# A change to a kernel

A Trainium2 kernel in raw Bass. Each change is traced through the code before it is run; then its result is given, and at the end why.

## The inputs

The reference program's inputs, by name, type and shape:

~~~text
x: float32 [8, 128, 256]
ctx_2048: float32 [8, 128, 256]
L0_attn_Wq: float32 [2048, 256]
L0_attn_Wk: float32 [512, 256]
L0_attn_Wv: float32 [512, 256]
L0_attn_Wo: float32 [256, 2048]
L0_xattn_ssm_kernel: float32 [16, 256]
L0_xattn_D: float32 [16]
L0_ffn_W_gate: float32 [16, 256]
L0_ffn_W_qkv: float32 [768, 256]
~~~

## The kernel

This version passes the check below. Parts that the changes do not touch are left out, as marked.

~~~python
import concourse.bass as bass
from concourse import mybir
from contextlib import ExitStack
FP32 = mybir.dt.float32
BF16 = mybir.dt.bfloat16
FP32R = mybir.dt.float32r
ALU = mybir.AluOpType
ACT = mybir.ActivationFunctionType
AX = mybir.AxisListType
P = 128
NB = 8
D = 256
C = D // P
NG = 4
HG = 4
NH = NG * HG
# ... lines 17 to 48 left out
ITEMS = [ROPED_ITEMS + [f"C{n}" for n in convs] + ["V"] for convs in CONVS_OF]
ITEMS_BEFORE = [sum(len(own) for own in ITEMS[:u]) for u in range(len(ITEMS) + 1)]
ROPED = ["K", "Q0", "Q1", "Q2", "Q3"]
def decoder_kernel(nc, xt_d, x_d, wqkv_d, wo_d, toep_d, dcoef_d, ctx_d, wf_d, cos_d, sin_d, ident_d,
                   anti_d, causal_d, ties_d, out_d):
    ctx = ExitStack()
    with ctx:
        def sb(name, shape, dt=FP32):
            return ctx.enter_context(nc.sbuf_tensor(name, shape, dt))
        def sem(name):
            return ctx.enter_context(nc.semaphore(name))
        x_raw = sb("x_raw", [P, C, TOK])
        x_hi = sb("x_hi", [P, NS, C, TOK], FP32R)
        x_lo = sb("x_lo", [P, NS, C, TOK], FP32R)
        x = sb("x", [P, NB, D])
        w_raw = sb("w_raw", [P, C, 6 * P])
        w_hi = sb("w_hi", [P, C, 6 * P], FP32R)
        w_lo = sb("w_lo", [P, C, 6 * P], FP32R)
        wo_raw = sb("wo_raw", [P, HG, D])
        wo_hi = sb("wo_hi", [P, 2, HG, D], FP32R)
        wo_lo = sb("wo_lo", [P, 2, HG, D], FP32R)
        toep = sb("toep", [P, 2, 2, D])
        dcoef = sb("dcoef", [P, XH])
        ctxT = sb("ctxT", [P, C, XH * NB, HD])
        kv = sb("kv", [P, 2, C, 2 * NB, NPAIR])
        y36 = sb("y36", [P, NB, C, XH, NPAIR])
        cos = sb("cos", [P, P])
        sin = sb("sin", [P, P])
        ident = sb("ident", [P, P])
        anti = sb("anti", [P, P])
        identb = sb("identb", [P, P], BF16)
        causal_raw = sb("causal_raw", [P, P])
        causal = sb("causal", [P, P], BF16)
        filler = sb("filler", [P, P], BF16)
        ties = sb("ties", [P, FH])
        q_rope = sb("q_rope", [P, 2, HG, TOK])
        k_rope = sb("k_rope", [P, 2, TOK])
        vT = sb("vT", [P, TOK])
        v_hi = sb("v_hi", [P, 2, TOK], FP32R)
        v_lo = sb("v_lo", [P, 2, TOK], FP32R)
        v_last = sb("v_last", [P, TOK])
        rot = sb("rot", [P, 2, TOK])
        t_cos = sb("t_cos", [P, 2, TOK])
        t_sin = sb("t_sin", [P, 2, TOK])
        neg_max = sb("neg_max", [P, 2, HG])
        fneg_max = sb("fneg_max", [P, FC, HG])
        den = sb("den", [P, 2, HG])
        rden = sb("rden", [P, 2, HG])
        prob = sb("prob", [P, 2, HG * P])
        probT = sb("probT", [P, 2, HG * P])
        probT_hi = sb("probT_hi", [P, 2, HG * P], FP32R)
        probT_lo = sb("probT_lo", [P, 2, HG * P], FP32R)
        head_hi = sb("head_hi", [P, 2, HG * P], FP32R)
        head_lo = sb("head_lo", [P, 2, HG * P], FP32R)
        stats = sb("stats", [P, BH, 6])
        mean_var1 = sb("mean_var1", [P, NB, 2])
        rstd1 = sb("rstd1", [P, NB])
        stats_of = [sb(f"stats{n}", [P, 6]) for n in (2, 3)]
        mean_var_of = [sb(f"mean_var{n}", [P, 2]) for n in (2, 3)]
        var_eps1 = sb("var_eps1", [P, NB])
# ... lines 109 to 114 stand in the diff
            q_rope[:, 0, :, :].rearrange("p h t -> p (h t)"))]
        kblock = w_raw[:, :, D:2 * D]
        wf = sb("wf", [P, C, 3 * D + FH])
        qmix = sb("qmix", [P, 2, D])
        mixT = t_cos[:, :, 0:D]
        x2T = k_rope[:, :, 0:D]
        qf = w_raw[:, :, 0:D].rearrange("p j (n t) -> p j n t", t=P)
        gate = sb("gate", [P, FH])
        gexp = sb("gexp", [P, FH])
        gneg = sb("gneg", [P, 1])
        gsum = sb("gsum", [P, 1])
        gprob = sb("gprob", [P, 1])
        gscore = sb("gscore", [P, FH])
        gbest = sb("gbest", [P, 1])
        chosen = sb("chosen", [P, FH])
        kv_masked = x_raw[:, 0, :].rearrange("p (n d h) -> p n d h", n=2, h=FH)
        kv_shared = sb("kv_shared", [P, 2, FD])
        krep = sb("krep", [P, 2 * (P + FD)])
        vext = sb("vext", [P, NB, YW])
        yT = vT[:, :]
        last_yT = t_sin[:, 0, :]
        last_yden = sb("last_yden", [P, FH])
        yden = sb("yden", [P, FH])
        ynorm = [own.rearrange("p (h d) -> p h d", d=FD) for own in (x_raw[:, 1, 0:D], x_raw[:, 1, D:2 * D])]
        bank = [ctx.enter_context(nc.psum_tensor(f"bank{i}", [P, 512], FP32)) for i in range(8)]
        proj_bank = [bank[0], bank[1]]
        score_bank = [bank[2], bank[3]]
        probT_bank, headT_bank = bank[4], bank[5]
        acc_bank = [bank[6], bank[7]]
        front_bank = dict(zip(FRONT, [bank[0], bank[1], bank[6], bank[7], bank[4], bank[0]]))
        first_conv_bank = acc_bank[1]
        first_x1_bank = acc_bank[1]
        fscore_bank = [bank[4], bank[5], bank[3]]
        fprobT_bank = bank[2]
        mix_bank, tf_bank, kvf_bank, y_bank = bank[0], bank[1], bank[6], bank[7]
        filler_bank = bank[3]
        LAST_B = NB - 1
        PART = ((0, FC - 1), (FC - 1, FC))
        last_yT_bank = [mix_bank, y_bank]
        last_y_bank = [tf_bank, fprobT_bank]
        def turn_bank(b, c):
            return tf_bank if b == LAST_B and c % 2 else fprobT_bank
        in_xt = sem("in_xt")
        x_hi_done = sem("x_hi_done")
        x_lo_done = sem("x_lo_done")
        w_hi_done = sem("w_hi_done")
        x_hi_first = sem("x_hi_first")
        x_lo_first = sem("x_lo_first")
        w_hi_first = sem("w_hi_first")
        w_lo_first = sem("w_lo_first")
        w_hi_second = sem("w_hi_second")
        first_conv_done = sem("first_conv_done")
        w_lo_done = sem("w_lo_done")
        wo_hi_done = sem("wo_hi_done")
        wo_lo_done = sem("wo_lo_done")
        in_x_first = [sem(f"in_x_first{c}") for c in range(C)]
        in_w_first = sem("in_w_first")
        in_w_second = sem("in_w_second")
        in_w = sem("in_w")
        in_wo = sem("in_wo")
# ... lines 175 to 182 left out
        const_set = sem("const_set")
# ... lines 184 to 198 left out
        exp_done = sem("exp_done")
        rden_done = sem("rden_done")
        norm_done = sem("norm_done")
        pt_done = sem("pt_done")
        pthi_done = sem("pthi_done")
        ptcopy_done = sem("ptcopy_done")
        pv_done = sem("pv_done")
# ... lines 206 to 287 left out
        def _(sp):
# ... lines 289 to 297 left out
            def load_wo(g):
                sp.wait_ge(wo_lo_done, g)
                sp.dma_start(wo_raw[:, :, :], wo_d[:, HG * g:HG * g + HG, :]).then_inc(in_wo, 16)
# ... lines 301 to 315 left out
            sp.dma_start(wo_raw[:, :, :], wo_d[:, 0:HG, :]).then_inc(in_wo, 16)
# ... lines 317 to 339 left out
        def _(pe):
# ... lines 341 to 373 left out
            def scores(u, k):
# ... lines 375 to 377 left out
                if isinstance(u, int) and 4 * u + k < 2:
                    pass
                else:
                    pe.wait_ge(exp_done, 4 * u + k - 1)
                for h in range(HG):
                    last = pe.matmul(score_bank[k % 2][:, h * P:(h + 1) * P],
                                     q_rope[:, j, h, k * P:(k + 1) * P],
                                     k_rope[:, j, k * P:(k + 1) * P], start=True, stop=True)
                last.then_inc(scores_done, 1)
            def keep_busy(n):
                pe.wait_ge(filler_set, 1)
                for _ in range(n):
                    pe.matmul(filler_bank[:, :].rearrange("p (h k) -> p h k", k=P), filler[:, :],
                              filler[:, :].unsqueeze(1).to_broadcast([P, 4, P]), start=True, stop=True)
            def front_project(name):
                if name == "K":
                    pe.wait_ge(w_hi_first, 1)
                if name == "Q0":
                    pe.wait_ge(w_hi_second, 1)
                if name == "V":
                    pe.wait_ge(cos_done, 1)
                if name == "Q2":
                    pe.wait_ge(w_lo_done, 2)
                project(0, name, front_bank[name], front=True)
            def front_scores(k, heads):
                for h in heads:
                    if k == 0 and h == 0:
                        pe.wait_ge(rope_done, 1)
                    if k == 0:
                        pe.wait_ge(cos_done, h + 2)
                        pe.wait_ge(sin_done, h + 2)
                    for part in range(2):
                        last = pe.matmul(score_bank[k][:, h * P:(h + 1) * P],
                                         q_rope[:, part, h, k * P:(k + 1) * P],
                                         k_rope[:, 0, k * P:(k + 1) * P], start=(part == 0), stop=(part == 1))
                if heads[-1] == HG - 1:
                    last.then_inc(scores_done, 1)
            def bank_free(u, i):
                if i >= 2:
                    name, un = ITEMS[u][i - 2], u + 1
                elif u == 0:
                    name, un = ["Q0", "V"][i], 0
                else:
                    name, un = ITEMS[u - 1][len(ITEMS[u - 1]) - 2 + i], u
                if name == "V":
                    pe.wait_ge(v_done, un + 1)
                elif name[0] == "C":
                    pe.wait_ge(conv_done, int(name[1:]) + 1)
                else:
                    pe.wait_ge(cos_done, rope_count(un, name))
            def item(u, name):
                bank_free(u, ITEMS[u].index(name))
                if name[0] == "C":
                    conv(int(name[1:]), item_bank(u, name))
                else:
                    if name == "K" and u == 0:
                        pe.wait_ge(x_lo_done, 1)
                    if name in ("K", "Q2") and u in W_FIRST_IN:
                        pe.wait_ge(w_lo_done, 2 * W_FIRST_IN[u] + (1 if name == "K" else 2))
                    project(HALF_OF[u + 1], name, item_bank(u, name))
            def turn(u, k):
                t = 4 * u + k
                pe.wait_ge(norm_done, t + 1)
                if k:
                    pe.wait_ge(ptcopy_done, t)
                for h in range(HG):
                    last = pe.transpose(probT_bank[:, h * P:(h + 1) * P],
                                        prob[:, k % 2, h * P:(h + 1) * P], ident[:, :])
                last.then_inc(pt_done, 1)
            def values(u, k):
                j = u % 2
                t = 4 * u + k
                if k == 0:
                    pe.wait_ge(v_done, u + 1)
                if k:
                    pe.wait_ge(head_lo_done, t)
                own = slice(k * P, (k + 1) * P)
                if u == UNITS - 1:
                    pe.wait_ge(ptcopy_done, t + 1)
                    pe.matmul(headT_bank[:, :], v_last[:, own], probT[:, k % 2, :],
                              start=True, stop=True).then_inc(pv_done, 1)
                    return
                pe.wait_ge(pthi_done, t + 1)
                pe.matmul(headT_bank[:, :], v_hi[:, j, own], probT_hi[:, k % 2, :],
                          start=True, stop=False)
                pe.matmul(headT_bank[:, :], v_lo[:, j, own], probT_hi[:, k % 2, :],
                          start=False, stop=False)
                pe.wait_ge(ptcopy_done, t + 1)
                pe.matmul(headT_bank[:, :], v_hi[:, j, own], probT_lo[:, k % 2, :],
                          start=False, stop=True).then_inc(pv_done, 1)
            def output(u, k):
                g = GROUP_OF[u]
                t = 4 * u + k
                if k == 0:
                    pe.wait_ge(wo_lo_done, g + 1)
                if u == 0 and k == 2:
                    pe.wait_ge(conv_done, 1)
                if u == UNITS - 2 and k == 2:
                    pe.wait_ge(qmix_done, 2)
                pe.wait_ge(head_lo_done, t + 1)
                for h in range(HG):
                    for n, (hp, wp) in enumerate(((head_hi, wo_hi), (head_hi, wo_lo),
                                                  (head_lo, wo_hi))):
                        last = pe.matmul(acc_bank[k // 2][:, (k % 2) * D:(k % 2 + 1) * D],
                                         hp[:, k % 2, h * P:(h + 1) * P], wp[:, g % 2, h, :],
                                         start=(h + n == 0), stop=(h == HG - 1 and n == 2))
                last.then_inc(wo_done, 1)
            def mix_bank_free(kind, b):
                at = MIX_ORDER.index((kind, b))
                if at == 0:
                    pe.wait_ge(cos_done, len(ROPED) * UNITS)
                    return
                before, of = MIX_ORDER[at - 1]
                if before == "x1":
                    pe.wait_ge(qmix_done, of + 1)
                elif before == "mix":
                    pe.wait_ge(ln2[0], of + 1)
                else:
                    pe.wait_ge(x2copy_done, of + 1)
            def x1_turn(b):
                pe.wait_ge(ln1[4], b + 1)
                if b == 1:
                    pe.wait_ge(qmix_done, 1)
                if b >= 2:
                    mix_bank_free("x1", b)
                for c in range(C):
                    at = c * P if b >= 2 else b * D + c * P
# ... lines 505 to 556 left out
            def fscores(b, pair):
# ... lines 558 to 562 left out
                if b == 0 and pair == 1:
                    pe.wait_ge(exp_done, 4 * UNITS)
# ... lines 565 to 642 left out
            front_scores(0, range(3, HG))
            front_scores(1, range(HG))
# ... lines 645 to 1005 left out
        def _(act):
# ... lines 1007 to 1057 left out
            def exps(u, k):
# ... lines 1059 to 1062 left out
                for h in range(HG):
                    last = act.activation(prob[:, k % 2, h * P:(h + 1) * P],
                                          score_bank[k % 2][:, h * P:(h + 1) * P], ACT.Exp,
                                          bias=neg_max[:, k % 2, h:h + 1],
                                          accum_out=den[:, k % 2, h:h + 1])
                last.then_inc(exp_done, 1)
# ... lines 1069 to 1118 left out
            def values_in(b):
                act.wait_ge(shared_done, b + 1)
                act.wait_ge(gprob_done, b + 1)
                act.wait_ge(const_set, 1)
# ... lines 1123 to 1430 left out
            fprob_copy(4, 3)
            gate_copy(6)
            fexps(5, 1)
            gate_exp(6)
            yT_copy(4)
            fprob_copy(5, 0)
            fexps(5, 2)
            query_copy(6)
            fprob_copy(5, 1)
            values_in(6)
            key_copy(6)
            x2_copy(7)
            fprob_copy(5, 2)
            fexps(5, 3)
            fexps(6, 0)
            gate_copy(7)
            fprob_copy(5, 3)
            fexps(6, 1)
            gate_exp(7)
            fprob_copy(6, 0)
            fexps(6, 2)
            query_copy(7)
            yT_copy(5)
            key_copy(7)
            fprob_copy(6, 1)
            fexps(6, 3)
            values_in(7)
            fprob_copy(6, 2)
            fexps(7, 0)
            fprob_copy(6, 3)
            fexps(7, 1)
            yT_copy(6)
            fprob_copy(7, 0)
            fprob_copy(7, 1)
            fexps(7, 2)
            fexps(7, 3)
            fprob_copy(7, 2)
            last_yT_copy(0)
            last_yT_copy(1)
        @block.vector
        def _(dve):
            def take_cos(u_next, j_next, name, bank_in):
                r, par = rope_count(u_next, name), rope_parity(j_next, name)
                dve.wait_ge(rot_done, r)
                if not (isinstance(r, int) and r <= 2):
                    dve.wait_ge(rope_done, r - 2)
                dve.tensor_tensor(t_cos[:, par, :].rearrange("p (b t) -> p b t", b=BH),
                                  bank_in[:, :].rearrange("p (b t) -> p b t", b=BH),
                                  cos[:, :].unsqueeze(1).to_broadcast([P, BH, P]),
                                  ALU.mult).then_inc(cos_done, 1)
            def add_sin(u_next, j_next, name):
                r, par = rope_count(u_next, name), rope_parity(j_next, name)
                if name == "K":
                    dst = k_rope[:, j_next % 2, :]
                else:
                    dst = q_rope[:, j_next % 2, int(name[1]), :]
                dve.wait_ge(cos_done, r)
                dve.wait_ge(sin_done, r)
                dve.tensor_tensor(dst, t_cos[:, par, :], t_sin[:, par, :], ALU.add
                                  ).then_inc(rope_done, 1)
# ... lines 1491 to 1496 stand in the diff
            def split_lo(lo, raw, hi, hi_ready, count, done):
                dve.wait_ge(hi_ready, count)
                dve.tensor_tensor(lo, raw, hi.bitcast(FP32), ALU.subtract).then_inc(done, 1)
            def split_w(n, part):
                cols = slice(part * 3 * P if n + part else P, (part + 1) * 3 * P)
                ready, count = (w_hi_done, 2 * n + part) if n + part else (w_hi_second, 1)
                split_lo(w_lo[:, :, cols], w_raw[:, :, cols], w_hi[:, :, cols], ready, count, w_lo_done)
            def add_skip(n):
                j = n % 2
                if n == 0:
                    dve.wait_ge(in_skip, 32)
                dve.wait_ge(in_toep[j], 8 * (n - j) + 16)
                for hh in range(2):
                    last = dve.scalar_tensor_tensor(toep[:, j, hh, 0:P], anti[:, :],
                                                    dcoef[:, 2 * n + hh:2 * n + hh + 1],
                                                    toep[:, j, hh, 0:P], ALU.mult, ALU.add)
                last.then_inc(toep_done, 1)
            def first_w_high():
                dve.wait_ge(in_w_first, 16)
                dve.tensor_copy(w_hi[:, :, 0:P], w_raw[:, :, 0:P]).then_inc(w_hi_first, 1)
            def first_w_low():
                split_lo(w_lo[:, :, 0:P], w_raw[:, :, 0:P], w_hi[:, :, 0:P], w_hi_first, 1, w_lo_first)
            def split_x_first(c):
                split_lo(x_lo[:, 0, c, :], x_raw[:, c, :], x_hi[:, 0, c, :], x_hi_first, c + 1, x_lo_first)
            def split_x(half):
                split_lo(x_lo[:, half, :, :], x_raw[:, :, :], x_hi[:, half, :, :], x_hi_done, 1, x_lo_done)
            def front_cos(name):
                dve.wait_ge(rot_done, rope_count(0, name))
                dve.tensor_tensor(q_rope[:, 0, int(name[1]), :].rearrange("p (b t) -> p b t", b=BH),
                                  front_bank[name][:, :].rearrange("p (b t) -> p b t", b=BH),
                                  cos[:, :].unsqueeze(1).to_broadcast([P, BH, P]),
                                  ALU.mult).then_inc(cos_done, 1)
            def front_add():
                dve.wait_ge(scores_done, 2)
                dve.wait_ge(cos_done, len(ROPED))
                dve.wait_ge(sin_done, len(ROPED))
                late = slice(2 * P, TOK)
                dve.tensor_tensor(q_rope[:, 0, :, late], q_rope[:, 0, :, late], q_rope[:, 1, :, late],
                                  ALU.add).then_inc(rope_done, HG)
            def front_cos_K():
                dve.wait_ge(in_trig, 32)
                take_cos(0, 0, "K", front_bank["K"])
            def front_add_K():
                add_sin(0, 0, "K")
            def row_max(u, k):
                t = 4 * u + k
                dve.wait_ge(scores_done, t + 1)
# ... lines 1544 to 1553 stand in the diff
                dve.wait_ge(v_hi_done, u_next + 1)
                dve.tensor_tensor(v_lo[:, j_next, :], bank_in[:, :], v_hi[:, j_next, :].bitcast(FP32),
                                  ALU.subtract).then_inc(v_done, 1)
            def accumulate(u, a):
                dve.wait_ge(wo_done, 4 * u + 2 * a + 2)
                if a == 0:
                    dve.wait_ge(in_x, 16)
                first = HALF_OF[u] * BH + 2 * a
                own = x[:, first:first + 2, :]
                dve.tensor_tensor(own, acc_bank[a][:, :].rearrange("p (b n) -> p b n", b=2), own,
                                  ALU.add).then_inc(acc_done, 1)
            def cos_item(u, name):
                take_cos(u + 1, u + 1, name, item_bank(u, name))
            def add_item(u, name):
                add_sin(u + 1, u + 1, name)
            def prob_copy(u, k):
                t = 4 * u + k
                dve.wait_ge(pt_done, t + 1)
                two_back(dve, pv_done, u, k)
                dve.tensor_copy(probT[:, k % 2, :], probT_bank[:, :]).then_inc(ptcopy_done, 1)
            def prob_low(u, k):
                t = 4 * u + k
                dve.wait_ge(pthi_done, t + 1)
                two_back(dve, pv_done, u, k)
                dve.tensor_tensor(probT_lo[:, k % 2, :], probT_bank[:, :],
                                  probT_hi[:, k % 2, :].bitcast(FP32), ALU.subtract
                                  ).then_inc(ptcopy_done, 1)
            def head_low(u, k):
                t = 4 * u + k
                dve.wait_ge(head_hi_done, t + 1)
                dve.tensor_tensor(head_lo[:, k % 2, :], headT_bank[:, :],
                                  head_hi[:, k % 2, :].bitcast(FP32), ALU.subtract
                                  ).then_inc(head_lo_done, 1)
            def first_stats(s):
                dve.wait_ge(acc_done, 2 * HALF_ENDS[s] + 2)
                for i in range(BH):
                    last = dve.bn_stats(stats[:, i, :], x[:, s * BH + i, :])
                last.then_inc(ln1[0], 1)
                dve.wait_ge(ln1[0], s + 1)
                for i in range(BH):
                    last = dve.bn_aggr(mean_var1[:, s * BH + i, :], stats[:, i, :])
                last.then_inc(ln1[1], 1)
                dve.wait_ge(ln1[1], s + 1)
                dve.tensor_scalar(var_eps1[:, s * BH:(s + 1) * BH], mean_var1[:, s * BH:(s + 1) * BH, 1],
                                  EPS, None, ALU.add).then_inc(ln1[2], 1)
            def first_apply(b):
                dve.wait_ge(ln1[3], b // BH + 1 if isinstance(b, int) else NS)
                dve.tensor_scalar(x[:, b, :], x[:, b, :], mean_var1[:, b, 0:1], rstd1[:, bass.ds(b, 1)],
                                  ALU.subtract, ALU.mult).then_inc(ln1[4], 1)
            def norm_stats(n, ln, b, src):
                if ln is ln3 and b == LAST_B:
                    dve.wait_ge(last_sum_done, 1)
                else:
                    dve.wait_ge(ln[0], b + 1)
                dve.bn_stats(stats_of[n][:, :], src).then_inc(ln[1], 1)
            def norm_aggr(n, ln, b):
                dve.wait_ge(ln[1], b + 1)
                dve.memset(carrier[:, n:n + 1], 0.0)
                dve.bn_aggr(mean_var_of[n][:, :], stats_of[n][:, :]).then_inc(ln[2], 1)
            def norm_eps(n, ln, b):
                dve.wait_ge(ln[2], b + 1)
# ... lines 1615 to 1657 left out
            def share(b):
# ... lines 1659 to 1666 left out
                dve.reciprocal(gprob[:, 0:1], gsum[:, 0:1]).then_inc(gprob_done, 1)
# ... lines 1668 to 1671 left out
                dve.tensor_copy(kz, kv_shared[:, 0, :].unsqueeze(1).unsqueeze(1).to_broadcast([P, 2, FC, FD])
                                ).then_inc(krep_done, 1)
            def frow_max(b, c):
                dve.wait_ge(fscores_done, 4 * b + c + 1)
                dve.tensor_reduce(fneg_max[:, c, :],
                                  fscore_bank[(4 * b + c) % 3][:, :].rearrange("p (h k) -> p h k", h=4),
                                  axis=AX.X, op=ALU.max, negate=True).then_inc(fmax_done, 1)
            y = kvf_bank[:, :].rearrange("p (h d) -> p h d", h=FH)
            def y_flat(b):
                return ynorm[b % 2][:, :, :].rearrange("p h d -> p (h d)")
            def y_invert(b):
                dve.wait_ge(y_done, b + 1)
                dve.reciprocal(yden[:, :], y[:, :, FD]).then_inc(yden_done, 1)
            def y_scale(b):
                dve.wait_ge(yden_done, b + 1)
                dve.tensor_tensor(ynorm[b % 2][:, :, :], y[:, :, 0:FD],
                                  yden[:, :].unsqueeze(2).to_broadcast([P, FH, FD]), ALU.mult
                                  ).then_inc(ynorm_done, 1)
            def last_scale(n):
                heads = slice(4 * PART[n][0], 4 * PART[n][1])
                wide = heads.stop - heads.start
                turned = last_y_bank[n][:, :].rearrange("p (h d) -> p h d", h=FH)[:, heads, :]
                own = ynorm[LAST_B % 2][:, heads, :]
                dve.wait_ge(last_y_done, n + 1)
                dve.reciprocal(last_yden[:, heads], turned[:, :, FD]).then_inc(last_yden_done, 1)
                dve.wait_ge(last_yden_done, n + 1)
                dve.tensor_tensor(own, turned[:, :, 0:FD],
                                  last_yden[:, heads].unsqueeze(2).to_broadcast([P, wide, FD]), ALU.mult
                                  ).then_inc(last_ynorm_done, 1)
                dve.wait_ge(last_ynorm_done, n + 1)
                last = dve.tensor_tensor(own, own, x[:, LAST_B, :].rearrange("p (h d) -> p h d", d=FD)[:, heads, :],
                                         ALU.add)
                if n == 1:
                    last.then_inc(last_sum_done, 1)
            def ffn_norm(b):
                n = 0 if b == LAST_B else 1
                norm_stats(n, ln3, b, y_flat(b))
                norm_aggr(n, ln3, b)
                norm_eps(n, ln3, b)
            def ffn_apply(b):
                norm_apply(0 if b == LAST_B else 1, ln3, b, y_flat(b), x[:, b, :])
            def last_turn_copy():
                dve.wait_ge(fpt_done, 4 * NB)
                dve.tensor_copy(probT[:, (FC - 1) % 2, :], turn_bank(LAST_B, FC - 1)[:, :]
                                ).then_inc(last_ptcopy_done, 1)
            set_constants()
            first_w_high()
            first_w_low()
            split_x_first(0)
            split_x_first(1)
            split_w(0, 0)
            split_w(0, 1)
            front_cos_K()
            front_add_K()
            front_cos("Q0")
            front_cos("Q1")
            front_cos("Q2")
            front_cos("Q3")
            split_x(1)
            row_max(0, 0)
# ... lines 1732 to 1740 stand in the diff
            prob_low(0, 0)
# ... lines 1742 to 1748 stand in the diff
            cos_item(0, "Q2")
# ... lines 1750 to 1756 stand in the diff
            head_low(0, 2)
            prob_low(0, 3)
            row_max(1, 0)
# ... lines 1760 to 1769 stand in the diff
            prob_low(1, 0)
            cos_item(1, "K")
            cos_item(1, "Q0")
            prob_low(1, 1)
            add_item(1, "K")
            cos_item(1, "Q1")
            head_low(1, 0)
            add_item(1, "Q0")
            add_item(1, "Q1")
            row_max(1, 2)
# ... lines 1780 to 1787 stand in the diff
            prob_low(1, 2)
            accumulate(0, 1)
            row_max(2, 0)
            row_max(2, 1)
# ... lines 1792 to 1798 stand in the diff
            add_item(2, "K")
            add_skip(3)
# ... lines 1801 to 1808 stand in the diff
            add_item(2, "Q1")
            head_low(2, 0)
            prob_low(2, 1)
            cos_item(2, "Q2")
            cos_item(2, "Q3")
            head_low(2, 1)
            add_item(2, "Q2")
# ... lines 1816 to 1825 stand in the diff
            row_max(3, 1)
            prob_low(2, 3)
            cos_item(3, "K")
            add_item(3, "K")
# ... lines 1830 to 1836 stand in the diff
            row_max(3, 2)
            row_max(3, 3)
            prob_low(3, 0)
            cos_item(3, "Q2")
# ... lines 1841 to 1863 stand in the diff
            add_item(4, "K")
            prob_low(4, 0)
            cos_item(4, "Q0")
            cos_item(4, "Q1")
            accumulate(3, 0)
            add_skip(6)
            add_item(4, "Q0")
            add_item(4, "Q1")
            cos_item(4, "Q2")
            cos_item(4, "Q3")
            head_low(4, 0)
            row_max(4, 2)
            row_max(4, 3)
            add_item(4, "Q2")
# ... lines 1878 to 1899 stand in the diff
            cos_item(5, "Q0")
            add_item(5, "K")
            add_item(5, "Q0")
            cos_item(5, "Q1")
            add_item(5, "Q1")
            prob_low(5, 1)
            head_low(5, 0)
            cos_item(5, "Q2")
# ... lines 1908 to 1914 stand in the diff
            row_max(6, 0)
# ... lines 1916 to 1928 stand in the diff
            row_max(6, 2)
            prob_low(6, 0)
            cos_item(6, "Q0")
# ... lines 1932 to 1938 stand in the diff
            prob_low(6, 1)
            row_max(6, 3)
# ... lines 1941 to 1947 stand in the diff
            row_max(7, 0)
            row_max(7, 1)
            set_mask()
            first_apply(1)
            head_low(6, 2)
            prob_low(6, 3)
# ... lines 1954 to 1967 stand in the diff
            head_low(7, 1)
# ... lines 1969 to 1975 stand in the diff
            first_apply(3)
            gating(0)
            head_low(7, 3)
            add_mix(1)
            mix_norm(1)
            share(0)
            accumulate(7, 1)
            second_apply(1)
            first_stats(1)
            frow_max(0, 0)
            frow_max(0, 1)
            mix_sum(2)
            gating(1)
            frow_max(0, 2)
            add_mix(2)
            first_apply(4)
            mix_norm(2)
            share(1)
            second_apply(2)
            frow_max(0, 3)
            first_apply(5)
            first_apply(6)
            first_apply(7)
            frow_max(1, 0)
            frow_max(1, 1)
            gating(2)
            mix_sum(3)
            frow_max(1, 2)
            frow_max(1, 3)
            share(2)
            y_invert(0)
            y_scale(0)
            add_mix(3)
            mix_norm(3)
            ffn_norm(0)
            second_apply(3)
            frow_max(2, 0)
            frow_max(2, 1)
            mix_sum(4)
            gating(3)
            frow_max(2, 2)
            frow_max(2, 3)
            ffn_apply(0)
            share(3)
            add_mix(4)
            mix_norm(4)
            y_invert(1)
            y_scale(1)
            second_apply(4)
            frow_max(3, 0)
            mix_sum(5)
            frow_max(3, 1)
            gating(4)
            frow_max(3, 2)
            add_mix(5)
            frow_max(3, 3)
            mix_norm(5)
            share(4)
            ffn_norm(1)
            second_apply(5)
# ... lines 2036 to 2068 left out
            frow_max(6, 3)
            share(7)
            frow_max(7, 0)
            frow_max(7, 1)
            ffn_norm(3)
            ffn_apply(3)
            ffn_norm(4)
            ffn_apply(4)
            y_invert(5)
            y_scale(5)
            frow_max(7, 2)
            frow_max(7, 3)
            y_invert(6)
            y_scale(6)
            ffn_norm(5)
            ffn_apply(5)
            ffn_norm(6)
            last_turn_copy()
            ffn_apply(6)
            last_scale(0)
            last_scale(1)
            ffn_norm(7)
            ffn_apply(7)
        @block.gpsimd
        def _(pool):
            def pairs(n, distances=range(HD)):
                head, buf = 2 * n, n % 2
                if n == 0:
                    pool.wait_ge(in_ctx, 16)
                if n >= 2:
                    pool.wait_ge(proj_done, conv_proj_count(4 * (n - 2) + 3))
                src = ctxT[:, :, head * NB:(head + 2) * NB, :]
                for d in distances:
                    at, wide = PAIR_AT[d], HD - d
                    last = pool.tensor_tensor(kv[:, buf, :, :, at:at + wide], src[:, :, :, 0:wide],
                                              src[:, :, :, d:HD], ALU.mult)
                if distances[-1] == HD - 1:
                    last.then_inc(kv_done, 1)
            def times_sin(u_next, j_next, name):
                r, par = rope_count(u_next, name), rope_parity(j_next, name)
                pool.wait_ge(rot_done, r)
                if not (isinstance(r, int) and r <= 2):
                    pool.wait_ge(rope_done, r - 2)
                pool.tensor_tensor(t_sin[:, par, :].rearrange("p (b t) -> p b t", b=BH),
                                   rot[:, par, :].rearrange("p (b t) -> p b t", b=BH),
                                   sin[:, :].unsqueeze(1).to_broadcast([P, BH, P]), ALU.mult
                                   ).then_inc(sin_done, 1)
            def front_sin(name):
                r, par = rope_count(0, name), rope_parity(0, name)
                pool.wait_ge(rot_done, r)
                pool.tensor_tensor(q_rope[:, 1, int(name[1]), :].rearrange("p (b t) -> p b t", b=BH),
                                   rot[:, par, :].rearrange("p (b t) -> p b t", b=BH),
                                   sin[:, :].unsqueeze(1).to_broadcast([P, BH, P]), ALU.mult
                                   ).then_inc(sin_done, 1)
            def front_sin_K():
                pool.wait_ge(in_trig, 32)
                times_sin(0, 0, "K")
            def split_wo(g):
                pool.wait_ge(wo_hi_done, g + 1)
                if g >= 2:
                    pool.wait_ge(wo_done, 4 * NS * (g - 1))
# ... lines 2130 to 2136 stand in the diff
            def sin_item(u, name):
                times_sin(u + 1, u + 1, name)
            def first_power(half):
                pool.wait_ge(const_set, 1)
                power(rstd1[:, half * BH:(half + 1) * BH], var_eps1[:, half * BH:(half + 1) * BH], ln1, half + 1)
            def third_power(b):
                n = 0 if b == LAST_B else 1
                power(rstd_of[n][:, :], var_eps_of[n][:, :], ln3, b + 1)
            def second_power(b):
                power(rstd_of[0][:, :], var_eps_of[0][:, :], ln2, b + 1)
            def products(b, distances):
                j = b % 2
                if distances[0] == 0:
                    if b == 0:
                        pool.wait_ge(conv_done, CONV * UNITS)
                    pool.wait_ge(qmix_done, b + 1)
                    at_least(pool, mixT_done, b, 2)
                last = pair_products(pool, b, j, distances)
                if distances[-1] == HD - 1:
                    last.then_inc(prod_done, 1)
            def add_ffn(b):
                pool.wait_ge(ynorm_done, b + 1)
                pool.wait_ge(ln2[5], b + 1)
                y_flat = ynorm[b % 2][:, :, :].rearrange("p h d -> p (h d)")
                pool.tensor_tensor(y_flat, y_flat, x[:, b, :], ALU.add).then_inc(ln3[0], 1)
            def power(dst, src, ln, count):
                pool.wait_ge(ln[-3], count)
                pool.tensor_tensor(dst, src, half_pow[:, 0:dst.shape[1]], ALU.pow).then_inc(ln[-2], 1)
            front_sin_K()
            front_sin("Q0")
            front_sin("Q1")
            front_sin("Q2")
            front_sin("Q3")
            pairs(0, range(0, 3))
            pairs(0, range(3, HD))
            normalize(0, 0)
            normalize(0, 1)
            sin_item(0, "K")
            sin_item(0, "Q0")
            split_wo(0)
            sin_item(0, "Q1")
            normalize(0, 2)
            sin_item(0, "Q2")
            sin_item(0, "Q3")
            normalize(0, 3)
            pairs(1, range(0, 3))
            pairs(1, range(3, HD))
            normalize(1, 0)
            normalize(1, 1)
            pairs(2, range(0, 3))
            sin_item(1, "K")
            sin_item(1, "Q0")
            sin_item(1, "Q1")
            sin_item(1, "Q2")
            sin_item(1, "Q3")
            normalize(1, 2)
            pairs(2, range(3, HD))
            normalize(1, 3)
            split_wo(1)
            pairs(3, range(0, 3))
            normalize(2, 0)
# ... lines 2198 to 2295 left out
def _layouts(a):
# ... lines 2297 to 2302 left out
    wq = np.asarray(a["L0_attn_Wq"]).reshape(NG, HG * P, D)
# ... lines 2304 to 2343 left out
~~~

## The check

Each version is built for the chip and then run in the instruction-level simulator with its race detector on. The run must end, and the outputs must be finite and agree with the reference within bounds. A version can fail by a data race, a semaphore race, a deadlock, NaN or inf, wrong values, a read of memory that it has not written, or a refusal by the build. The simulator fills memory that was never written with NaN and refuses most reads of bytes that still belong to an earlier tile. The race detector takes semaphore waits and drains, with what follows from them, as order. Queue order serves between TensorE's matmuls and transposes, except in the row-tile case below; on another engine it does not order a compute instruction's write after an earlier compute instruction's read, whatever the distance. It also counts as data races, when nothing orders them, two engines on one PSUM bank and 32-partition quadrant, reads included; two matmuls from different row tiles of one tiling mode into one bank and quadrant; and two Pool instructions in which different Q7 cores both read or both write the same 16 partitions, the cores being counted from each operand's start partition. A wait on an engine's compute instruction covers its earlier compute instructions. Most reads of SBUF or PSUM bytes last written under another tensor's name are refused, padding included.

## Change 1, to the kernel above

~~~diff
--- before.py
+++ after.py
@@ -109,6 +109,7 @@
         var_eps_of = [sb(f"var_eps{n}", [P, 1]) for n in (2, 3)]
         rstd_of = [sb(f"rstd{n}", [P, 1]) for n in (2, 3)]
         half_pow = sb("half_pow", [P, BH])
+        minus_one = sb("minus_one", [P, HG])
         carrier = sb("carrier", [P, 2])
         prod = [own.rearrange("p (a j i) -> p a j i", j=HD, i=HD) for own in (
             kv[:, :, :, :, :].rearrange("p n c a m -> p (n c a m)")[:, 0:C * XH * HD * HD],
@@ -1491,6 +1492,7 @@
             def set_constants():
                 dve.memset(filler[:, :], 1.0).then_inc(filler_set, 1)
                 dve.memset(half_pow[:, :], -0.5)
+                dve.memset(minus_one[:, :], -1.0)
                 dve.memset(krep[:, :], 0.0)
                 dve.memset(vext[:, :, FD + 1:YW], 0.0)
                 dve.memset(vext[:, :, FD:FD + 1], 1.0).then_inc(const_set, 1)
@@ -1544,10 +1546,6 @@
                 dve.tensor_reduce(neg_max[:, k % 2, :],
                                   score_bank[k % 2][:, :].rearrange("p (h k) -> p h k", h=HG),
                                   axis=AX.X, op=ALU.max, negate=True).then_inc(max_done, 1)
-            def invert(u, k):
-                t = 4 * u + k
-                dve.wait_ge(exp_done, t + 1)
-                dve.reciprocal(rden[:, k % 2, :], den[:, k % 2, :]).then_inc(rden_done, 1)
             def value_low(u_next):
                 bank_in = item_bank(u_next - 1, "V") if u_next else front_bank["V"]
                 j_next = u_next % 2
@@ -1732,9 +1730,7 @@
             value_low(0)
             row_max(0, 1)
             front_add()
-            invert(0, 0)
             add_skip(0)
-            invert(0, 1)
             row_max(0, 2)
             cos_item(0, "K")
             cos_item(0, "Q0")
@@ -1742,7 +1738,6 @@
             add_item(0, "K")
             cos_item(0, "Q1")
             row_max(0, 3)
-            invert(0, 2)
             head_low(0, 0)
             prob_low(0, 1)
             add_item(0, "Q0")
@@ -1750,7 +1745,6 @@
             add_item(0, "Q1")
             cos_item(0, "Q3")
             head_low(0, 1)
-            invert(0, 3)
             prob_low(0, 2)
             add_item(0, "Q2")
             add_item(0, "Q3")
@@ -1760,10 +1754,8 @@
             row_max(1, 1)
             add_skip(1)
             add_skip(2)
-            invert(1, 0)
             accumulate(0, 0)
             split_w(1, 0)
-            invert(1, 1)
             head_low(0, 3)
             value_low(1)
             split_w(1, 1)
@@ -1780,8 +1772,6 @@
             row_max(1, 3)
             cos_item(1, "Q2")
             cos_item(1, "Q3")
-            invert(1, 2)
-            invert(1, 3)
             add_item(1, "Q2")
             add_item(1, "Q3")
             head_low(1, 1)
@@ -1792,7 +1782,6 @@
             value_low(2)
             accumulate(1, 0)
             prob_low(1, 3)
-            invert(2, 0)
             cos_item(2, "K")
             cos_item(2, "Q0")
             head_low(1, 2)
@@ -1801,8 +1790,6 @@
             row_max(2, 2)
             head_low(1, 3)
             prob_low(2, 0)
-            invert(2, 1)
-            invert(2, 2)
             row_max(2, 3)
             add_item(2, "Q0")
             cos_item(2, "Q1")
@@ -1816,10 +1803,8 @@
             add_item(2, "Q3")
             split_w(2, 0)
             row_max(3, 0)
-            invert(2, 3)
             add_skip(4)
             prob_low(2, 2)
-            invert(3, 0)
             split_w(2, 1)
             value_low(3)
             accumulate(1, 1)
@@ -1830,7 +1815,6 @@
             head_low(2, 2)
             cos_item(3, "Q0")
             cos_item(3, "Q1")
-            invert(3, 1)
             add_item(3, "Q0")
             add_item(3, "Q1")
             head_low(2, 3)
@@ -1841,23 +1825,19 @@
             cos_item(3, "Q3")
             accumulate(2, 0)
             head_low(3, 0)
-            invert(3, 2)
             add_item(3, "Q2")
             add_item(3, "Q3")
             accumulate(2, 1)
             prob_low(3, 1)
-            invert(3, 3)
             prob_low(3, 2)
             head_low(3, 1)
             row_max(4, 0)
             row_max(4, 1)
             split_w(3, 0)
             prob_low(3, 3)
-            invert(4, 0)
             head_low(3, 2)
             split_w(3, 1)
             add_skip(5)
-            invert(4, 1)
             cos_item(4, "K")
             value_low(4)
             head_low(3, 3)
@@ -1878,22 +1858,17 @@
             add_item(4, "Q3")
             prob_low(4, 1)
             accumulate(3, 1)
-            invert(4, 2)
-            invert(4, 3)
             row_max(5, 0)
             prob_low(4, 2)
             head_low(4, 1)
             add_skip(7)
             prob_low(4, 3)
-            invert(5, 0)
             row_max(5, 1)
             head_low(4, 2)
             value_low(5)
             row_max(5, 2)
-            invert(5, 1)
             accumulate(4, 0)
             cos_item(5, "K")
-            invert(5, 2)
             prob_low(5, 0)
             row_max(5, 3)
             head_low(4, 3)
@@ -1908,7 +1883,6 @@
             cos_item(5, "Q3")
             add_item(5, "Q2")
             add_item(5, "Q3")
-            invert(5, 3)
             head_low(5, 1)
             prob_low(5, 2)
             split_w(4, 0)
@@ -1916,13 +1890,11 @@
             row_max(6, 1)
             prob_low(5, 3)
             accumulate(4, 1)
-            invert(6, 0)
             head_low(5, 2)
             accumulate(5, 0)
             head_low(5, 3)
             split_w(4, 1)
             value_low(6)
-            invert(6, 1)
             accumulate(5, 1)
             first_stats(0)
             cos_item(6, "K")
@@ -1932,7 +1904,6 @@
             add_item(6, "K")
             add_item(6, "Q0")
             cos_item(6, "Q1")
-            invert(6, 2)
             first_apply(0)
             head_low(6, 0)
             add_item(6, "Q1")
@@ -1941,7 +1912,6 @@
             cos_item(6, "Q2")
             cos_item(6, "Q3")
             add_item(6, "Q2")
-            invert(6, 3)
             add_item(6, "Q3")
             head_low(6, 1)
             prob_low(6, 2)
@@ -1954,14 +1924,11 @@
             accumulate(6, 0)
             row_max(7, 2)
             head_low(6, 3)
-            invert(7, 0)
-            invert(7, 1)
             mix_sum(0)
             prob_copy(7, 0)
             add_mix(0)
             mix_norm(0)
             prob_copy(7, 1)
-            invert(7, 2)
             head_low(7, 0)
             row_max(7, 3)
             second_apply(0)
@@ -1969,7 +1936,6 @@
             first_apply(2)
             accumulate(6, 1)
             prob_copy(7, 2)
-            invert(7, 3)
             accumulate(7, 0)
             mix_sum(1)
             head_low(7, 2)
@@ -2130,7 +2096,13 @@
                 pool.tensor_tensor(wo_lo[:, g % 2, :, :], wo_raw[:, :, :], wo_hi[:, g % 2, :, :].bitcast(FP32),
                                    ALU.subtract).then_inc(wo_lo_done, 1)
             def normalize(u, k):
-                pool.wait_ge(rden_done, 4 * u + k + 1)
+                t = 4 * u + k
+                if t == 0:
+                    pool.wait_ge(const_set, 1)
+                pool.wait_ge(exp_done, t + 1)
+                pool.tensor_tensor(rden[:, k % 2, :], den[:, k % 2, :], minus_one[:, :], ALU.pow
+                                   ).then_inc(rden_done, 1)
+                pool.wait_ge(rden_done, t + 1)
                 own = prob[:, k % 2, :].rearrange("p (h k) -> p h k", h=HG)
                 pool.tensor_tensor(own, own, rden[:, k % 2, :].unsqueeze(2).to_broadcast([P, HG, P]),
                                    ALU.mult).then_inc(norm_done, 1)
~~~

### Trace

1. The diff, hunk by hunk.
 - Buffers: adds `minus_one` [128, 4] FP32 in SBUF.
 - `set_constants`: adds `dve.memset(minus_one[:, :], -1.0)` ahead of the memset that increments `const_set`.
 - DVE helpers: removes `invert`, with its wait on `exp_done`, its read of `den` and its write of `rden`.
 - DVE schedule hunks: remove all 32 `invert(u, k)` calls and move no other call.
 - Pool `normalize`: waits `const_set` at t = 0, waits `exp_done`, writes `rden[:, k % 2, :]` by `ALU.pow` with `rden_done`, waits `rden_done`, then multiplies `prob` as before.

2. Are the bytes of `minus_one` written before their first read? The memset precedes `dve.memset(vext[:, :, FD:FD + 1], 1.0).then_inc(const_set, 1)`, and a wait on an engine's compute instruction covers its earlier compute instructions. At t = 0 Pool runs `pool.wait_ge(const_set, 1)` before the first pow, and later trips follow that wait on Pool. `set_constants()` is the first DVE call and contains no wait, so the count arrives. The written and read names match.

3. Is the pow legal? Destination, source and exponent are each [128, 4] FP32 in SBUF, starting at partition 0. PSUM, which the Trainium skill's GPSIMD page bars to that engine, is not involved. `power` issues the same `pool.tensor_tensor(..., ALU.pow)` form on FP32 columns. `den` is a sum of exponentials with the row maximum subtracted, hence about 1 or more. `den` to the power -1 is its reciprocal, finite and free of NaN.

4. Space. The constants on the left-out lines are not printed. With TOK = 512, BH = 4, NS = 2, XH = 16, HD = 8, NPAIR = 36 and FH = FD = 16, which fit the printed shapes, the buffers sum as follows.
 - The x buffers take 28672 bytes, the w buffers 18432 and the wo buffers 20480.
 - `toep`, `dcoef`, `ctxT`, `kv` and `y36` take 58432; the tables from `cos` to `ties` take 3392.
 - Rope, V and rot buffers take 45056; prob and head buffers take 24576.
 - Small statistics take about 490, and `wf`, `qmix` and the rest about 11020.
 - The sum is about 210550 against about 208 KiB, and the growth is 16 bytes, or 32 if padded. On those values it fits.

5. Is `rden` ordered on Pool itself? The Trainium skill warns on GPSIMD that one Pool instruction does not fence the next. The pow increments `rden_done` and `pool.wait_ge(rden_done, t + 1)` stands before the multiply: count 1 at t = 0, 18 at t = 17, 32 at t = 31. Only Pool increments the semaphore now, once per trip in order. The read after write is closed.

6. Can the pow at t + 2 overwrite `rden` while the multiply of t still reads it? Pool first waits `exp_done >= t + 3`. `exps(t + 2)` overwrites the same `prob[:, k % 2, :]` that PE transposed at t, so it needs that transpose finished. The transpose waits `norm_done >= t + 1`, which the multiply of t increments. ACT's guard sits on left-out lines 1059 to 1062. The DVE order cannot supply it: `row_max(0, 2)` precedes `prob_low(0, 0)`, so the guard is on ACT. The chain multiply, `norm_done`, `pt_done`, exps, `exp_done`, pow holds. The same chain keeps ACT's write of `den` at t + 2 behind Pool's read of `den` at t, because that read precedes the multiply and its completion was waited for.

7. What did DVE lose with its 32 waits on `exp_done`? Question: can `row_max(t + 2)` rewrite `neg_max[:, k % 2, :]` while `exps(t)` reads it as bias? `row_max(t + 2)` waits `scores_done >= t + 3`. The scores for t + 2 wait `exp_done >= t + 1`: `pe.wait_ge(exp_done, 4 * u + k - 1)`. At t + 2 = 2 the value is 1, at 17 it is 16, at 31 it is 30. So `exps(t)` has ended, and the score bank has no DVE against ACT overlap either. Trips 0 and 1 skip that wait and are first uses.

8. Do other DVE calls lean on the removed waits? Against ACT, `prob_low` waits `pthi_done`, `head_low` waits `head_hi_done`, `take_cos` waits `rot_done`, and `value_low` waits `v_hi_done`. These order both data and PSUM banks. The PE progress through the scores of t, learned from `exp_done` t + 1, was already known, since `row_max(t)` waits `scores_done` t + 1. DVE writing `q_rope[:, 1, 0, :]` in `add_item(0, "Q0")` after `front_add` read it is covered by `cos_done` from a later DVE instruction.

9. What did others learn about DVE through the old `rden_done`? For k = 0, `turn` has no `ptcopy_done` wait, although it overwrites `probT_bank`, which `prob_low(u - 1, 3)` reads. Could the old `invert(u, 0)` have been the order? In the old listing `invert(3, 0)` stands before `prob_low(2, 3)`, so for u = 3 it supplied nothing and another order was needed. The printed source of one is `values(u - 1, 3)`, with `pe.wait_ge(ptcopy_done, t + 1)`, standing before `turn(u, 0)` on PE. For u = 1, 2, 4, 5, 6 and 7 the old invert did follow the copy. The PE call order is left out, so those units rest on the same pattern. DVE's listing agrees: `prob_low(0, 3)` comes well before the point at which unit 1 was normalized.

10. Pool's other work: `times_sin` waits `rot_done` and `rope_done`, `split_wo` waits `wo_hi_done` and `wo_done`, and `pairs` waits `proj_done`. None used `rden_done`. No cycle arises: Pool formerly waited for `rden_done`, which itself needed `exp_done`, and DVE now waits on less.

11. Weighing. No printed line leaves an access unordered. The riskiest new access is the Pool write of `rden`, closed by `pool.wait_ge(exp_done, t + 1)` and the `norm_done` chain. The residual doubt is the unprinted PE order around `turn(u, 0)`. The forecast is a pass.

Verdict before the run: it passes the check (chance of passing: 86 in 100).

### Result

The version failed with a data race.

~~~text
PsumBankConflict: PSUM bank conflict (core 0): PE WRITE(bank4) and the earlier DVE READ(bank4) both use PSUM bank 4, partitions 0-31, and nothing orders them: the earlier instruction is DVE instruction #133 and engine PE is only synchronized with DVE instructions through #132.
Prior Instruction I-3756 : DVE TensorTensor wait:S[pv_done]>=14 out=[dt.float32r@probT_lo_set+512:[[1024, 128], [1, 512]]] in=[dt.float32@bank4_set:[[512, 128], [1, 512]], dt.float32@probT_hi_set+512:[[1024, 128], [1, 512]]] op=AluOpType.subtract  update:S[ptcopy_done]++1
Current Instruction I-924 :  PE Matmult wait:S[norm_done]>=17 out=[dt.float32@bank4_set:[[512, 128], [1, 128]]] in=[dt.float32@ident_set:[[128, 128], [1, 128]], dt.float32@prob_set:[[1024, 128], [1, 128]]] start_tensor_calc=True stop_tensor_calc=True is_transpose=True tile_size=(128, 128) tile_position=(0, 0) 
~~~

## Trying a fix

PE's transpose waiting `norm_done` >= 17 is `turn(4, 0)`, t = 16. It overwrites bank4, `probT_bank`. DVE instruction #133, which waits `pv_done` >= 14, writes `probT_lo` and increments `ptcopy_done`, is `prob_low(3, 3)`, t = 15. PE is synchronized with DVE only through #132. `turn` skips its `ptcopy_done` wait at k = 0. Formerly `invert(4, 0)` followed `prob_low(3, 3)` on DVE, and its `rden_done` reached PE through `normalize` and `norm_done`; removing that call set the race off. Step 9 saw this but trusted `values(3, 3)` to come first on PE; it likely comes later. The repair tried here supplies `ptcopy_done` >= 4u in every `turn(u, 0)` after the first. Waiting inside `turn` covers all seven such places without relying on left-out call order.

~~~diff
--- before.py
+++ after.py
@@ -440,5 +440,5 @@
                 t = 4 * u + k
                 pe.wait_ge(norm_done, t + 1)
-                if k:
+                if not (isinstance(t, int) and t == 0):
                     pe.wait_ge(ptcopy_done, t)
                 for h in range(HG):
~~~

`turn(4, 0)` now waits `ptcopy_done` >= 16, the increment of `prob_low(3, 3)`. Each trip increments once, so unit starts ask 4, 8, up to 28. The old inverts already imposed this order for every later unit but 3, where the passing version needed some order too, so a deadlock is unlikely. Bank5 at unit 7 is covered by `prob_copy(7, 0)` after `head_low(6, 3)`. A hidden second race on left-out ACT or PE lines is the remaining risk. Chance of passing: 85 in 100.

The patched version passed the check.

The pass bears out that the missing bank wait was the fault. The message shows it for unit 4 only; at unit 3 the kernel before the change passed without this wait, so some other order may already serve there. The patched version was not run on a chip. It is a cure: the wait falls on the read's own completion. The change stays whole. The same wait in `normalize` at k = 0 would likely also do, since `norm_done` would carry the order to PE; it was not run, and the Pool order of most units is left out. That `values(3, 3)` comes later on PE follows from the message: had it come first, its wait for `ptcopy_done` >= 16 would have covered #133.

## Why change 1 failed

The deciding rule is in the check: two engines on one PSUM bank and quadrant race unless a wait orders them, and here the wait must cover the DVE read. The Trainium skill's PSUM page agrees: a TensorE write and a VectorE access there at once raise `PSUM_COLLISION` and can return wrong data. What protected the pair before was DVE queue position ahead of an `invert`. A chip is exposed whenever the two overlap; not run there.

The trace in hindsight. Step 9 went wrong. It found the exact place, then closed it with `values(u - 1, 3)` "standing before `turn(u, 0)` on PE". No printed line gives that order. The evidence was u = 3, where `invert(3, 0)` precedes `prob_low(2, 3)` and some other order must exist; that was carried over to six other units as "the same pattern". The message refutes it for u = 4.

The printed lines were enough to distrust the closing: `if k:` skips the bank wait, and `row_max(4, 0)`, which stands behind the new `exp_done` path, precedes the copy on DVE. After the change no printed wait joins the read to the write.

Step 11's "No printed line leaves an access unordered" is therefore false. Step 4's total rests on assumed constants, though the version did get through the build.

To carry over. When a step moves from one engine to another, list every earlier instruction on the old engine that its semaphore covered for later waiters, and find, for each conflicting pair, a chain of waits that still orders it. An order proved for one unit of a hand-interleaved schedule does not carry to the others.
